# A change to a kernel

A Trainium2 kernel in raw Bass. Each change is traced through the code before it is run; then its result is given, and at the end why.

## The inputs

From the reference program:

~~~python
kernel_name = 'mk_macaron_d1_jaxref_r4_72dc9d'
~~~

The reference program's inputs, by name, type and shape:

~~~text
L0_attn_x: float32 [1, 4096, 256]
L0_attn_W_q: float32 [256, 1024]
L0_attn_W_k: float32 [256, 1024]
L0_attn_W_v: float32 [256, 1024]
L0_attn_W_gate: float32 [256, 1024]
L0_attn_b_gate: float32 [1024]
L0_attn_W_o: float32 [1024, 256]
L0_ffn_router_w: float32 [256, 8]
L0_ffn_router_b: float32 [8]
L0_ffn_w_c_fc: float32 [8, 256, 1024]
L0_ffn_b_c_fc: float32 [8, 1, 1024]
L0_ffn_w_gate: float32 [8, 256, 1024]
L0_ffn_b_gate: float32 [8, 1, 1024]
L0_ffn_w_c_proj: float32 [8, 1024, 256]
L0_ffn_b_c_proj: float32 [8, 1, 256]
~~~

## The kernel

This version passes the check below. Parts that the changes do not touch are left out, as marked.

~~~python
from contextlib import ExitStack
import concourse.bass as bass
from concourse import mybir
ALU = mybir.AluOpType
ACT = mybir.ActivationFunctionType
AX_X = mybir.AxisListType.X
F32 = mybir.dt.float32
F32R = mybir.dt.float32r
BF16 = mybir.dt.bfloat16
U32 = mybir.dt.uint32
P = 128
T = 4096
C = 256
KC = C // P
TILES = T // P
EPS = 1e-5
E = 8
TOPK = 2
HID = 1024
HJ = HID // P
CAP = int(1.2 * TOPK * T // E)
ROWS = E * CAP
# ... lines 23 to 25 left out
GROUPS = [(s, min(512, CAP - s)) for s in range(0, CAP, 512)]
GROUP_TILES = [[(o, min(P, n - o)) for o in range(0, n, P)] for _, n in GROUPS]
Y_TILES = sum(len(t) for t in GROUP_TILES)
NG = len(GROUPS)
UNITS = NG * HJ
HEADS = 16
DH = 64
NPAIR = HEADS * DH // P
SUPER = 4
NSUP = TILES // SUPER
SW = SUPER * P
# ... lines 37 to 43 left out
RING = 16
assert ROWS % CLEAR_ROWS == 0 and NG == 3 and Y_TILES % 2 == 0
class Steps:
    def __init__(self, eng, sem):
        self.eng, self.sem, self.base, self.n = eng, sem, 0, 0
    def after(self, ins):
        ins.then_inc(self.sem, 1)
        self.n += 1
        self.eng.wait_ge(self.sem, self.base + self.n)
    def loop(self, lo, hi, per, body):
        start = self.base + self.n
        with self.eng.Fori(lo, hi) as i:
            self.base, self.n = start + (i - lo) * per, 0
            body(i)
            assert self.n == per, (self.n, per)
        self.base, self.n = start + (hi - lo) * per, 0
def macaron(nc, x_in, w_q, w_k, w_v, w_gate, b_gate, w_o, router_w, router_b,
            w_fc, b_fc, w_g, b_g, w_proj, b_proj, out):
    with ExitStack() as ctx:
        def sb(name, shape, dt=F32):
            return ctx.enter_context(nc.sbuf_tensor(name, shape, dt))
        def sem(name):
            return ctx.enter_context(nc.semaphore(name))
        expert_in = nc.dram_tensor("expert_in", (ROWS, C), F32, kind="Internal").ap()
        expert_out = nc.dram_tensor("expert_out", (ROWS, C), F32, kind="Internal").ap()
        x = sb("x", [P, TILES, C])
        wide = sb("wide", [P, 8192])
        temp = sb("temp", [P, 2048])
        rows = sb("rows", [P, 1024])
        halves = sb("halves", [P, 32768], F32R)
        ident = sb("ident", [P, P])
        causal = sb("causal", [P, P], BF16)
        before = sb("before", [P, P], BF16)
# ... lines 77 to 79 left out
        router = sb("router", [P, KC, E])
        router_bias = sb("router_bias", [P, E])
        rstd = sb("rstd", [P, TILES])
        read_slot = sb("read_slot", [P, PICKS], U32)
        weight1 = sb("weight1", [P, TILES])
        weight2 = sb("weight2", [P, TILES])
# ... lines 86 to 88 left out
        stats = sb("stats", [P, TILES, 6])
# ... lines 90 to 93 left out
        def part(t, at, *dims):
            n = 1
            for d in dims:
                n *= d
            v = t[:, at:at + n]
            names = "abc"[:len(dims)]
            if len(dims) == 1:
                return v
            return v.rearrange(f"p ({' '.join(names)}) -> p {' '.join(names)}",
                               **{names[i]: dims[i] for i in range(1, len(dims))})
        xn = part(wide, 0, TILES, C)
        raw_fc = part(wide, 0, KC, HID)
        raw_g = part(wide, 2048, KC, HID)
        raw_proj = part(wide, 4096, HJ, C)
        xg = [part(wide, 6144, 4, C), part(wide, 7168, 4, C)]
        got = part(wide, 0, RING, TOPK, C)
# ... lines 110 to 116 stand in the diff
        s_hi = [part(halves, 12288 + 8192 * i, HJ, 512) for i in range(2)]
# ... lines 118 to 124 stand in the diff
        small = part(temp, 1536, 128)
        hot = part(temp, 1664, 256).bitcast(BF16)
        resume = part(temp, 0, 256).bitcast(BF16)
        top1, top2 = small[:, 0:32], small[:, 32:64]
        rank12 = small[:, 64:128]
        pos = part(temp, 256, PICKS)
        slot = part(temp, 320, PICKS)
        over = part(temp, 384, PICKS)
        ones = part(temp, 1984, P // 2).bitcast(BF16)
        write_slot = part(temp, 1920, PICKS).bitcast(U32)
        v_sb = part(wide, 0, SUPER, HEADS * DH)
        near = part(wide, 4096, SUPER, 2 * (HALF + 1)).rearrange("p a (h n) -> p a h n", h=2)
        far = part(wide, 4616, SUPER, 2 * (HALF + 1)).rearrange("p a (h n) -> p a h n", h=2)
# ... lines 138 to 153 stand in the diff
        consts_made = sem("consts_made")
        pool_steps = sem("pool_steps")
        zero_made = sem("zero_made")
        cleared = sem("cleared")
        bias_turned, bias_set = sem("bias_turned"), sem("bias_set")
        stats_made, x_settled = sem("stats_made"), sem("x_settled")
        dve_steps = sem("dve_steps")
        act_steps = sem("act_steps")
        var_made = sem("var_made")
        std_made = sem("std_made")
        xn_made, xn_kept = sem("xn_made"), sem("xn_kept")
        xn_turned = sem("xn_turned")
        xnt_copied = sem("xnt_copied")
        logits_done = sem("logits_done")
# ... lines 168 to 175 left out
        fc_hi_made, fc_split = sem("fc_hi_made"), sem("fc_split")
        proj_hi_made, proj_split = sem("proj_hi_made"), sem("proj_split")
        bias_loaded = sem("bias_loaded")
        xg_loaded = [sem("xg_loaded0"), sem("xg_loaded1")]
        xg_turned = sem("xg_turned")
# ... lines 181 to 185 left out
        s_hi_made, s_split = sem("s_hi_made"), sem("s_split")
        y_done = sem("y_done")
        y_copied = sem("y_copied")
# ... lines 189 to 195 stand in the diff
        z_done, qk_done = sem("z_done"), sem("qk_done")
        z_used, log_made, log_summed = sem("z_used"), sem("log_made"), sem("log_summed")
        near_made, far_made, qk_made = sem("near_made"), sem("far_made"), sem("qk_made")
# ... lines 199 to 206 left out
        def as_f32(ap):
            return ap.bitcast(F32)
        def passes(hi_lo_a, hi_lo_b):
            (ah, al), (bh, bl) = hi_lo_a, hi_lo_b
            return [(ah, bh), (ah, bl), (al, bh)]
# ... lines 212 to 217 stand in the diff
                             x_in[0, i * n * P:(i + 1) * n * P, :].rearrange(tok, p=P)).then_inc(x_loaded[i], 16)
            sp.wait_ge(zero_made, 1)
            for at in range(0, ROWS, CLEAR):
                n = min(CLEAR, ROWS - at) // CLEAR_ROWS
                sp.dma_start(expert_in[at:at + n * CLEAR_ROWS, :].rearrange("(p a) c -> p (a c)", a=CLEAR_ROWS),
                             as_f32(halves[0:n, 0:CLEAR_ROWS * C])).then_inc(cleared, 16)
            def load_rows(r, e, n):
                u = r * E + e
                sp.wait_ge(xg_turned, [u * NG, u * NG, u * NG + 1][n])
# ... lines 227 to 230 left out
                sp.dma_start(xg[buf][:, 0:full, :],
                             expert_in[bass.ds(at, full * P), :].rearrange(tok, p=P)).then_inc(xg_loaded[buf], 16)
                if m % P:
                    sp.dma_start(xg[buf][0:m % P, full, :],
                                 expert_in[bass.ds(at + full * P, m % P), :]).then_inc(xg_loaded[buf], 16)
            def stage_fc(r, e):
                sp.wait_ge(fc_split, (r * E + e) * 8)
                sp.dma_start(raw_fc, w_fc[e].rearrange("(a p) n -> p a n", p=P)).then_inc(fc_staged, 16)
                sp.dma_start(raw_g, w_g[e].rearrange("(a p) n -> p a n", p=P)).then_inc(fc_staged, 16)
            def stage_proj(r, e):
                sp.wait_ge(proj_split, (r * E + e) * 4)
                sp.dma_start(raw_proj, w_proj[e].rearrange("(a p) n -> p a n", p=P)).then_inc(proj_staged, 16)
            def load_bias(r, e):
                sp.dma_start(y_bias, b_proj[e].to_broadcast([P, C])).then_inc(bias_loaded, 16)
            def store_y(r, e, t):
                u = r * E + e
                sp.wait_ge(y_copied, u * Y_TILES + t + 1)
                n = t // 4 if t < 8 else 2
# ... lines 249 to 264 stand in the diff
                    load_bias(r, e + 1)
            for r in range(2):
                sp.wait_ge(scattered, (r + 1) * PICKS * 16)
                load_rows(r, 0, 0)
                stage_fc(r, 0)
                load_rows(r, 0, 1)
                stage_proj(r, 0)
                load_bias(r, 0)
# ... lines 273 to 284 stand in the diff
            sp.wait_ge(stored, TILES * 16)
        @block.gpsimd
        def _(pool):
            steps = Steps(pool, pool_steps)
            steps.after(nc.gpsimd.memset(ident[:], 0.0))
            steps.after(nc.gpsimd.memset(causal[:], 1.0))
            steps.after(nc.gpsimd.memset(before[:], 1.0))
            steps.after(nc.gpsimd.memset(head_of[:], 1.0))
            nc.gpsimd.affine_select(out=ident[:], in_=ident[:], compare_op=ALU.not_equal, fill=1.0, base=0,
# ... lines 294 to 296 left out
            nc.gpsimd.affine_select(out=before[:], in_=before[:], compare_op=ALU.is_gt, fill=0.0, base=0,
                                    pattern=[[1, P]], channel_multiplier=-1).then_inc(consts_made, 1)
            nc.gpsimd.affine_select(out=head_of[:, 0:1], in_=head_of[:, 0:1], compare_op=ALU.is_ge, fill=0.0,
                                    base=DH - 1, pattern=[[0, 1]], channel_multiplier=-1).then_inc(consts_made, 1)
            nc.gpsimd.affine_select(out=head_of[:, 1:2], in_=head_of[:, 1:2], compare_op=ALU.is_ge, fill=0.0,
                                    base=-DH, pattern=[[0, 1]], channel_multiplier=1).then_inc(consts_made, 1)
# ... lines 303 to 313 stand in the diff
                    pool.wait_ge(cleared, CLEARS * 16)
                for k in range(PICKS):
                    pool.indirect_dma_start(expert_in, bass.IndirectOffsetOnAxis(ap=write_slot[:, k:k + 1], axis=0),
                                            xn[:, k % TILES, :], None, bounds_check=ROWS - 1,
# ... lines 318 to 331 stand in the diff
            pe.wait_ge(small_loaded, 16 * 5)
# ... lines 333 to 351 stand in the diff
            def turn(r, e, n):
                u = r * E + e
                buf = n % 2
                pe.wait_ge(xg_loaded[buf], [u * 48 + 16, u * 16 + 16, u * 48 + 48][n])
                pe.wait_ge(xt_split, u * NG + n)
                for kc in range(KC):
                    for i, (o, m) in enumerate(GROUP_TILES[n]):
                        t = pe.transpose(bank[6 + kc][:, o:o + m], xg[buf][0:m, i, kc * P:(kc + 1) * P],
                                         ident[0:m, 0:m])
                t.then_inc(xg_turned, 1)
            def up(r, e, n, js):
                u = r * E + e
                buf, w = n % 2, GROUPS[n][1]
                if js[0] == 0:
                    pe.wait_ge(xt_split, u * NG + n + 1)
                    if n == 0:
                        pe.wait_ge(fc_split, u * 8 + 8)
                for j in js:
                    unit = n * HJ + j
                    b = unit % 2
                    if unit >= 2:
                        pe.wait_ge(hg_made, u * UNITS + unit - 1)
# ... lines 374 to 379 left out
            def down(r, e, n):
                u = r * E + e
                buf = n % 2
                pe.wait_ge(s_split, u * UNITS + (n + 1) * HJ)
                if n == 0:
                    pe.wait_ge(proj_split, u * 4 + 4)
# ... lines 386 to 409 left out
            def attention():
                def turn_x(s):
                    pe.wait_ge(xna_made, s * SUPER + SUPER)
# ... lines 413 to 422 left out
                def project_z(s, g):
                    project(2, wz, g).then_inc(z_done, 1)
                def project_qk(s, g):
                    project(0, wq, g)
                    project(1, wk, g).then_inc(qk_done, 1)
# ... lines 428 to 463 left out
                def outputs(s, g):
# ... lines 465 to 468 left out
                    for c in range(SUPER):
                        pe.wait_ge(state_ready, G * SUPER + c + 1)
# ... lines 471 to 478 left out
                def out_projection(s):
                    pe.wait_ge(ot_split, s * NPAIR + NPAIR)
                    for b in range(SUPER):
                        if b >= 2:
                            pe.wait_ge(wo_added, s * SUPER + b - 1)
# ... lines 484 to 488 left out
                def supertile(s, last):
                    for g in range(NPAIR):
                        G = s * NPAIR + g
                        if g + 1 < NPAIR:
                            pe.wait_ge(z_used, G + 1)
                            project_z(s, g + 1)
                        scores(s, g)
                        if g:
                            outputs(s, g - 1)
                        additions(s, g)
                        if g + 1 < NPAIR:
                            project_qk(s, g + 1)
                    if not last:
                        turn_x(s + 1)
                    outputs(s, NPAIR - 1)
                    if not last:
                        pe.wait_ge(xa_split, (s + 1) * KC + KC)
                        project_z(s + 1, 0)
                        project_qk(s + 1, 0)
                    out_projection(s)
                    if not last:
                        values(s + 1)
                        pe.wait_ge(wo_added, s * SUPER + SUPER)
                        pe.wait_ge(state_kept, s * NPAIR + NPAIR)
                pe.wait_ge(aw_split, 5)
                pe.wait_ge(att_cleared, ATT_CLEARS)
                turn_x(0)
                pe.wait_ge(xa_split, KC)
# ... lines 517 to 531 left out
        def _(act):
            def copy(o, i):
                return nc.scalar.activation(o, i, ACT.Copy)
            steps = Steps(act, act_steps)
            def deviation(n):
# ... lines 537 to 552 stand in the diff
                for kc in range(KC):
                    copy(xt_hi[buf][:, kc, 0:w], bank[6 + kc][:, 0:w]).then_inc(xt_hi_made, 1)
            def expert(r, e, last):
                u = r * E + e
                def gate(unit):
                    w, b, j = GROUPS[unit // HJ][1], unit % 2, unit % HJ
                    act.wait_ge(up_done, u * UNITS + unit + 1)
                    nc.scalar.activation(g_sb[b][:, 0:w], bank[2 + b][:, 0:w], ACT.Identity,
                                         bias=bias_now[:, j:j + 1]).then_inc(g_copied, 1)
                def silu(unit):
                    n, j, b = unit // HJ, unit % HJ, unit % 2
                    w = GROUPS[n][1]
                    act.wait_ge(hg_made, u * UNITS + unit + 1)
                    nc.scalar.activation(hg[b][:, 0:w], hg[b][:, 0:w], ACT.Silu).then_inc(silu_made, 1)
                    act.wait_ge(silu_made, u * UNITS + unit + 1)
                    copy(s_hi[n % 2][:, j, 0:w], hg[b][:, 0:w]).then_inc(s_hi_made, 1)
                act.wait_ge(bias_set, u + 1)
                gate(0)
                for unit in range(UNITS):
# ... lines 572 to 575 left out
                    if unit == 2 * HJ - 1:
                        gate(unit + 1)
                    if unit % HJ == HJ // 2 and unit // HJ + 1 < NG:
                        turned(r, e, unit // HJ + 1)
                    if 1 <= unit < 5:
                        k = 2 * (unit - 1)
                        act.wait_ge(proj_staged, u * 16 + 16)
                        copy(pr_hi[:, k:k + 2, :], raw_proj[:, k:k + 2, :]).then_inc(proj_hi_made, 1)
                if not last:
                    act.wait_ge(fc_staged, u * 32 + 64)
# ... lines 586 to 597 stand in the diff
                        copy(xa[0][:, kc, :], bank[kc][:]).then_inc(xa_hi_made, 1)
                def log_decay(s, g, first=False):
                    G = s * NPAIR + g
# ... lines 601 to 604 left out
                    z = bank[2][:].rearrange("p (a h n) -> p a h n", h=2, n=HALF)
# ... lines 606 to 615 left out
                def turned_keys(s, g):
                    act.wait_ge(k_turned, s * NPAIR + g + 1)
                    copy(kdt.rearrange("p a n -> p (a n)"), bank[6][:]).then_inc(kdt_copied, 1)
                def split_o(s, g):
                    act.wait_ge(o_done, s * NPAIR + g + 1)
                    copy(ot[0][:, g, :], bank[5][:]).then_inc(ot_hi_made, 1)
                def values(s):
                    for n in range(2 * SUPER):
                        act.wait_ge(v_done, s * 8 + n + 1)
                        copy(v_sb[:, n // 2, n % 2 * 512:n % 2 * 512 + 512], bank[5 + n % 2][:]).then_inc(v_copied, 1)
                def supertile(s, last):
                    for g in range(NPAIR):
                        if g + 1 < NPAIR:
                            log_decay(s, g + 1)
# ... lines 630 to 635 stand in the diff
                        split_x(s + 1)
                    split_o(s, NPAIR - 1)
                    if not last:
# ... lines 639 to 644 stand in the diff
                values(0)
                with act.Fori(0, NSUP - 1) as s:
# ... lines 647 to 653 stand in the diff
                    split_fc(r * E, k)
                turned(r, 0, 0)
                with act.Fori(0, E - 1) as e:
# ... lines 657 to 661 left out
        def _(dve):
            steps = Steps(dve, dve_steps)
            v = nc.vector
            v.memset(as_f32(halves[:, 0:CLEAR_ROWS * C]), 0.0).then_inc(zero_made, 1)
            dve.wait_ge(small_loaded, 16 * 5)
            dve.wait_ge(consts_made, CONSTS)
            for n, o in enumerate((bias_fc, bias_g, bias_gate)):
                dve.wait_ge(bias_turned, n + 1)
                steps.after(v.tensor_scalar(o[:], bank[n][:, 0:o.shape[1]], -1.0 if o is bias_gate else 1.0, None,
                                            ALU.mult))
            def tile_of(t, i):
# ... lines 673 to 689 stand in the diff
                return v.tensor_scalar(o, tile_of(x, i), tile_of(stats, i)[:, 1:2], rstd[:, bass.ds(i, 1)],
                                       ALU.subtract, ALU.mult)
            def over_experts(ap):
                return ap.unsqueeze(2).to_broadcast([P, TILES, E])
            def choose(r, scores, top, k):
                steps.after(v.tensor_reduce(top, scores, AX_X, ALU.max))
                steps.after(v.tensor_tensor(eq, scores, over_experts(top), ALU.is_equal))
                steps.after(v.tensor_tensor(eq, eq, rank[:].unsqueeze(1).to_broadcast([P, TILES, E]), ALU.mult))
                best = rank12[:, k * TILES:(k + 1) * TILES]
                steps.after(v.tensor_reduce(best, eq, AX_X, ALU.max))
                steps.after(v.tensor_tensor(eq, rank[:].unsqueeze(1).to_broadcast([P, TILES, E]),
                                            over_experts(best), ALU.is_equal))
# ... lines 702 to 714 stand in the diff
                flat = "p i e -> p (i e)"
                steps.after(v.memset(ones, 1.0))
                steps.after(v.scalar_tensor_tensor(logits.rearrange(flat), eq.rearrange(flat), -BIG,
                                                   logits.rearrange(flat), ALU.mult, ALU.add))
                choose(r, logits, top2, 1).then_inc(hot_made, 1)
                v.tensor_tensor(weight2[:], top2, top1, ALU.subtract).then_inc(gap_made, 1)
                steps.after(v.memset(resume, 1.0))
                steps.after(v.memset(resume.rearrange("p (e j) -> p e j", e=E)[:, :, 0:1], 0.0))
                dve.wait_ge(counted, r + 1)
                steps.after(v.tensor_tensor_scan(taken, resume, bank[4][:], 0.0, ALU.mult, ALU.add))
# ... lines 725 to 731 left out
                v.tensor_tensor(write_slot[:], over, pos, ALU.add).then_inc(slots_made, 1)
                steps.after(v.tensor_scalar(pos, pos, float(CAP - 1), None, ALU.min))
                steps.after(v.tensor_tensor(read_slot[:], pos, slot, ALU.add))
                dve.wait_ge(exp_made, r + 1)
                steps.after(v.tensor_scalar(weight1[:], weight2[:], 1.0, None, ALU.add))
                steps.after(v.reciprocal(weight1[:], weight1[:]))
                steps.after(v.scalar_tensor_tensor(weight2[:], weight2[:], 0.5, weight1[:], ALU.mult, ALU.mult))
                steps.after(v.tensor_scalar(weight1[:], weight1[:], 0.5, None, ALU.mult))
            def split_fc(done, k):
                raw, hi, lo = ((raw_fc, fc_hi, fc_lo), (raw_g, gw_hi, gw_lo))[k // 4]
# ... lines 742 to 747 stand in the diff
                    dve.wait_ge(xt_hi_made, ((r * E + e) * NG + n) * KC + kc + 1)
                    i = v.tensor_tensor(xt_lo[buf][:, kc, 0:w], bank[6 + kc][:, 0:w],
                                        as_f32(xt_hi[buf][:, kc, 0:w]), ALU.subtract)
                i.then_inc(xt_split, 1)
            def expert(r, e, last):
                u = r * E + e
                def product(unit):
                    w, b, col = GROUPS[unit // HJ][1], unit % 2, e * HJ + unit % HJ
                    dve.wait_ge(g_copied, u * UNITS + unit + 1)
                    if unit != 1:
                        dve.wait_ge(s_split, u * UNITS + max(unit - 1, 0))
                    v.scalar_tensor_tensor(hg[b][:, 0:w], bank[b][:, 0:w], bias_fc[:, bass.ds(col, 1)],
                                           g_sb[b][:, 0:w], ALU.add, ALU.mult).then_inc(hg_made, 1)
                def low(unit):
                    n, j, b = unit // HJ, unit % HJ, unit % 2
                    w, buf = GROUPS[n][1], n % 2
                    dve.wait_ge(s_hi_made, u * UNITS + unit + 1)
                    v.tensor_tensor(s_lo[buf][:, j, 0:w], hg[b][:, 0:w], as_f32(s_hi[buf][:, j, 0:w]),
                                    ALU.subtract).then_inc(s_split, 1)
                def project_low(k):
                    dve.wait_ge(proj_hi_made, u * 4 + k + 1)
                    at = (slice(None), slice(2 * k, 2 * k + 2), slice(None))
                    v.tensor_tensor(pr_lo[at], raw_proj[at], as_f32(pr_hi[at]), ALU.subtract).then_inc(proj_split, 1)
                def y_out(t):
# ... lines 772 to 775 left out
                    v.tensor_tensor(y_sb[0:m, t % 2, :], bank[4 + t % 2][0:m, 0:C], y_bias[0:m, :],
                                    ALU.add).then_inc(y_copied, 1)
# ... lines 778 to 780 left out
                for unit in range(UNITS):
# ... lines 782 to 786 left out
                    if unit and unit != 2 * HJ:
                        low(unit - 1)
                    if unit % HJ == HJ // 2 + 1 and unit // HJ + 1 < NG:
                        turned(r, e, unit // HJ + 1)
                    if 2 <= unit < 6:
                        project_low(unit - 2)
                low(UNITS - 1)
                for t in range(4, Y_TILES):
                    if not last and t < 8:
                        split_fc(u * 8 + 8, 2 * (t - 4))
# ... lines 797 to 826 stand in the diff
                    v.memset(t[:, :, 0, HALF:HALF + 1], 1.0).then_inc(att_cleared, 1)
                for h in range(2):
# ... lines 829 to 837 stand in the diff
                        v.tensor_tensor(xa[1][:, kc, :], bank[kc][:], as_f32(xa[0][:, kc, :]),
                                        ALU.subtract).then_inc(xa_split, 1)
                def sum_logs(s, g):
                    dve.wait_ge(log_made, s * NPAIR + g + 1)
                    for c in range(SUPER):
                        for gates in (far[:, c, 0, HALF - 1::-1], far[:, c, 1, 0:HALF]):
                            ins = v.tensor_tensor_scan(gates, gates, limit[:], 0.0, ALU.add, ALU.min)
                    ins.then_inc(log_summed, 1)
                def scaled(s, g):
                    G = s * NPAIR + g
# ... lines 848 to 856 left out
                    for o, i, w, part_, at in ((q, bq, far, lower, first), (q, bq, near, upper, second),
                                               (kd, bk, near, lower, first), (kd, bk, far, upper, second)):
                        ins = v.tensor_tensor(o[:, :, part_], i[:, :, part_], w[at], ALU.mult)
                    ins.then_inc(qk_made, 1)
                def mask(s, g):
# ... lines 862 to 865 left out
                    for h in range(2):
# ... lines 867 to 869 left out
                        ins = v.tensor_tensor(prob[h][upper, :, upper], sc[upper, :, upper],
                                              causal[upper, upper].unsqueeze(1).to_broadcast([HALF, SUPER, HALF]),
                                              ALU.mult)
                    ins.then_inc(prob_made, 1)
                def chain(s, g):
# ... lines 875 to 877 left out
                    for c in range(SUPER):
                        src = state[:, g, :] if c == 0 else state_sum[:]
                        two = "p (h n) -> p h n"
                        v.scalar_tensor_tensor(state_in[:, c, :].rearrange(two, h=2), src.rearrange(two, h=2),
                                               carry[:, g % 2, c:c + 1],
                                               head_of[:].unsqueeze(2).to_broadcast([P, 2, DH]),
                                               ALU.mult, ALU.mult).then_inc(state_ready, 1)
                        dve.wait_ge(state_ready, G * SUPER + c + 1)
                        steps.after(v.tensor_tensor(state_sum[:], bank[7][:, c * P:(c + 1) * P],
                                                    state_in[:, c, :], ALU.add))
                    v.tensor_scalar(state[:, g, :], state_sum[:], leave[:, g % 2:g % 2 + 1], None,
                                    ALU.mult).then_inc(state_kept, 1)
                    dve.wait_ge(state_kept, G + 1)
                def split_o(s, g):
                    dve.wait_ge(ot_hi_made, s * NPAIR + g + 1)
                    v.tensor_tensor(ot[1][:, g, :], bank[5][:], as_f32(ot[0][:, g, :]),
                                    ALU.subtract).then_inc(ot_split, 1)
                def add_output(s, b):
                    i = s * SUPER + b
                    dve.wait_ge(wo_done, i + 1)
                    v.tensor_tensor(tile_of(x, i), bank[3 + b % 2][:, 0:C], tile_of(x, i),
                                    ALU.add).then_inc(wo_added, 1)
                def supertile(s, last):
                    for g in range(NPAIR):
                        if g:
                            chain(s, g - 1)
                        if g + 1 < NPAIR:
                            sum_logs(s, g + 1)
# ... lines 906 to 913 stand in the diff
                    if not last:
                        split_x(s + 1)
                    split_o(s, NPAIR - 1)
                    if not last:
                        sum_logs(s + 1, 0)
                    add_output(s, 0)
                    add_output(s, 1)
                    if not last:
                        scaled(s + 1, 0)
                    add_output(s, 2)
                    add_output(s, 3)
                    for b in range(SUPER):
                        i = s * SUPER + b
# ... lines 927 to 944 stand in the diff
                turned(r, 0, 0)
                with dve.Fori(0, E - 1) as e:
                    expert(r, e, False)
# ... lines 948 to 954 stand in the diff
def kernel(**inputs):
    import numpy as _np
# ... lines 957 to 968 left out
~~~

## The check

Each version is built for the chip and then run in the instruction-level simulator with its race detector on. The run must end, and the outputs must be finite and agree with the reference within bounds. A version can fail by a data race, a semaphore race, a deadlock, NaN or inf, wrong values, a read of memory that it has not written, or a refusal by the build. The simulator fills memory that was never written with NaN and refuses most reads of bytes that still belong to an earlier tile. The race detector takes semaphore waits and drains, with what follows from them, as order. Queue order serves between TensorE's matmuls and transposes, except in the row-tile case below; on another engine it does not order a compute instruction's write after an earlier compute instruction's read, whatever the distance. It also counts as data races, when nothing orders them, two engines on one PSUM bank and 32-partition quadrant, reads included; two matmuls from different row tiles of one tiling mode into one bank and quadrant; and two Pool instructions in which different Q7 cores both read or both write the same 16 partitions, the cores being counted from each operand's start partition. A wait on an engine's compute instruction covers its earlier compute instructions. Most reads of SBUF or PSUM bytes last written under another tensor's name are refused, padding included.

## Change 1, to the kernel above

~~~diff
--- before.py
+++ after.py
@@ -110,7 +110,7 @@
         g_sb = [part(temp, 0, 512), part(temp, 512, 512)]
         hg = [part(temp, 1024, 512), part(temp, 1536, 512)]
         y_sb = part(rows, 0, 2, C)
-        xn_tile = part(rows, 0, 2, C)
+        xn_tile = part(rows, 0, SUPER, C)
         y_bias = part(rows, 512, C)
         fc_hi, fc_lo, gw_hi, gw_lo = (part(halves, 2048 * i, KC, HID) for i in range(4))
         pr_hi, pr_lo = (part(halves, 2048 * i, HJ, C) for i in (4, 5))
@@ -118,7 +118,7 @@
         s_lo = [part(halves, 16384 + 8192 * i, HJ, 512) for i in range(2)]
         xt_hi = [part(halves, 28672 + 2048 * i, KC, 512) for i in range(2)]
         xt_lo = [part(halves, 29696 + 2048 * i, KC, 512) for i in range(2)]
-        xnt = [part(temp, 0, KC, P), part(temp, 256, KC, P)]
+        xnt = part(temp, 1024, KC, SW)
         logits = part(temp, 512, TILES, E)
         eq = part(temp, 768, TILES, E)
         taken = part(temp, 1024, 512)
@@ -138,16 +138,19 @@
         qd = [part(wide, 5136, SUPER, P), part(wide, 5648, SUPER, P)]
         kd = part(wide, 6160, SUPER, P)
         prob = [part(wide, 6672, SUPER, P), part(wide, 7184, SUPER, P)]
+        stats_now = part(wide, 7696, SUPER, 6)
+        mean_now, var_now, rstd_now = (part(wide, 7720 + SUPER * i, SUPER) for i in range(3))
         kdt = part(temp, 0, SUPER, P)
         state_in = part(temp, 512, SUPER, P)
         state = part(temp, 1024, NPAIR, P)
         xna = part(rows, 0, SUPER, C)
-        raw_w = part(temp, 0, 2048)
+        raw_w = [part(wide, 2048 * i, 2048) for i in range(4)] + [part(temp, 0, 2048)]
         wq, wk, wz, wv = ([part(halves, 4096 * i, KC, 1024), part(halves, 4096 * i + 2048, KC, 1024)]
                           for i in range(4))
         wo = [part(halves, 16384, NPAIR, C), part(halves, 18432, NPAIR, C)]
         xa = [part(halves, 20480, KC, SW), part(halves, 21504, KC, SW)]
         ot = [part(halves, 22528, NPAIR, SW), part(halves, 26624, NPAIR, SW)]
+        got4 = part(halves, 30720, SUPER, TOPK, C).bitcast(F32)
         bank = [ctx.enter_context(nc.psum_tensor(f"bank{i}", [P, 512], F32)) for i in range(8)]
         x_loaded = [sem(f"x_loaded{i}") for i in range(4)]
         small_loaded = sem("small_loaded")
@@ -189,7 +192,9 @@
         y_stored = [sem("y_stored0"), sem("y_stored1")]
         rows_got = [sem(f"rows_got{i}") for i in range(RING)]
         row1_added, combined = sem("row1_added"), sem("combined")
-        aw_staged, aw_hi_made, aw_split = sem("aw_staged"), sem("aw_hi_made"), sem("aw_split")
+        aw_staged = [sem(f"aw_staged{i}") for i in range(5)]
+        aw_hi_made, aw_split = sem("aw_hi_made"), sem("aw_split")
+        stats4_made, var4_made, std4_made = sem("stats4_made"), sem("var4_made"), sem("std4_made")
         att_cleared = sem("att_cleared")
         xna_made, xna_turned = sem("xna_made"), sem("xna_turned")
         xa_hi_made, xa_split = sem("xa_hi_made"), sem("xa_split")
@@ -212,6 +217,11 @@
         tok = "(i p) c -> p i c"
         @block.sync
         def _(sp):
+            sp.dma_start(router[:], router_w.rearrange("(a p) e -> p a e", p=P)).then_inc(small_loaded, 16)
+            sp.dma_start(router_bias[:], router_b.rearrange("(a e) -> a e", a=1).to_broadcast([P, E])).then_inc(small_loaded, 16)
+            sp.dma_start(rows[0:E * HJ, 0:P], b_fc.rearrange("e a (j p) -> (e a j) p", p=P)).then_inc(small_loaded, 16)
+            sp.dma_start(rows[0:E * HJ, P:2 * P], b_g.rearrange("e a (j p) -> (e a j) p", p=P)).then_inc(small_loaded, 16)
+            sp.dma_start(rows[0:NPAIR, 2 * P:3 * P], b_gate.rearrange("(j p) -> j p", p=P)).then_inc(small_loaded, 16)
             for i in range(4):
                 n = TILES // 4
                 sp.dma_start(x[:, i * n:(i + 1) * n, :],
@@ -249,16 +259,28 @@
                 o, m = GROUP_TILES[n][t - 4 * n]
                 at = e * CAP + GROUPS[n][0] + o
                 sp.dma_start(expert_out[bass.ds(at, m), :], y_sb[0:m, t % 2, :]).then_inc(y_stored[t % 2], 16)
+            def stage_attention(n, *producer):
+                w = (w_q, w_k, w_gate, w_v, w_o)[n]
+                sp.wait_ge(*producer)
+                sp.dma_start(raw_w[n].rearrange("p (a n) -> p a n", a=w.shape[0] // P),
+                             w.rearrange("(a p) n -> p a n", p=P)).then_inc(aw_staged[n], 16)
             def expert(r, e, last):
                 load_rows(r, e, 2)
                 if not last:
                     stage_fc(r, e + 1)
                     stage_proj(r, e + 1)
+                elif r == 0:
+                    stage_attention(0, fc_split, E * 8)
+                    stage_attention(1, fc_split, E * 8)
+                    stage_attention(2, proj_split, E * 4)
+                    stage_attention(3, xg_turned, E * NG)
                 for t in range(4):
                     store_y(r, e, t)
                 if not last:
                     load_rows(r, e + 1, 0)
                     load_rows(r, e + 1, 1)
+                elif r == 0:
+                    stage_attention(4, s_split, E * UNITS)
                 for t in range(4, Y_TILES):
                     store_y(r, e, t)
                 if not last:
@@ -273,12 +295,6 @@
                 with sp.Fori(0, E - 1) as e:
                     expert(r, e, False)
                 expert(r, E - 1, True)
-                if r == 0:
-                    for n, w in enumerate((w_q, w_k, w_gate, w_v, w_o)):
-                        if n:
-                            sp.wait_ge(aw_split, n)
-                        sp.dma_start(raw_w.rearrange("p (a n) -> p a n", a=w.shape[0] // P),
-                                     w.rearrange("(a p) n -> p a n", p=P)).then_inc(aw_staged, 16)
             with sp.Fori(0, TILES) as i:
                 sp.wait_ge(combined, TILES + i + 1)
                 sp.dma_start(out[0, bass.ds(i * P, P), :], x[:, bass.ds(i, 1), :].rearrange("p a c -> p (a c)")).then_inc(stored, 16)
@@ -303,11 +319,6 @@
             nc.gpsimd.memset(limit[:], LIMIT).then_inc(consts_made, 1)
             nc.gpsimd.iota(rank[:], [[-1, E]], base=E, channel_multiplier=0,
                            allow_small_or_imprecise_dtypes=True).then_inc(consts_made, 1)
-            pool.dma_start(router[:], router_w.rearrange("(a p) e -> p a e", p=P)).then_inc(small_loaded, 16)
-            pool.dma_start(router_bias[:], router_b.rearrange("(a e) -> a e", a=1).to_broadcast([P, E])).then_inc(small_loaded, 16)
-            pool.dma_start(rows[0:E * HJ, 0:P], b_fc.rearrange("e a (j p) -> (e a j) p", p=P)).then_inc(small_loaded, 16)
-            pool.dma_start(rows[0:E * HJ, P:2 * P], b_g.rearrange("e a (j p) -> (e a j) p", p=P)).then_inc(small_loaded, 16)
-            pool.dma_start(rows[0:NPAIR, 2 * P:3 * P], b_gate.rearrange("(j p) -> j p", p=P)).then_inc(small_loaded, 16)
             for r in range(2):
                 pool.wait_ge(slots_made, r + 1)
                 if r == 0:
@@ -318,14 +329,15 @@
                                             oob_is_err=False).then_inc(scattered, 16)
                 for b in range(2):
                     pool.wait_ge(y_stored[b], (r + 1) * E * Y_TILES // 2 * 16)
+                ring, buffers = (SUPER, got4) if r == 0 else (RING, got)
                 for i in range(TILES):
-                    if i >= RING:
-                        pool.wait_ge(combined, r * TILES + i - RING + 1)
+                    if i >= ring:
+                        pool.wait_ge(combined, r * TILES + i - ring + 1)
                     for k in range(TOPK):
                         j = k * TILES + i
-                        pool.indirect_dma_start(got[:, i % RING, k, :], None, expert_out,
+                        pool.indirect_dma_start(buffers[:, i % ring, k, :], None, expert_out,
                                                 bass.IndirectOffsetOnAxis(ap=read_slot[:, j:j + 1], axis=0)
-                                                ).then_inc(rows_got[i % RING], 16)
+                                                ).then_inc(rows_got[i % ring], 16)
         @block.tensor
         def _(pe):
             pe.wait_ge(consts_made, CONSTS)
@@ -333,19 +345,19 @@
             for n, (k, at) in enumerate(((E * HJ, 0), (E * HJ, P), (NPAIR, 2 * P))):
                 pe.transpose(bank[n][:, 0:k], rows[0:k, at:at + P], ident[0:k, 0:k]).then_inc(bias_turned, 1)
             def route(r):
-                with pe.Fori(0, TILES // 2) as j:
-                    for b in range(2):
-                        pe.wait_ge(xn_made, r * TILES + j * 2 + b + 1)
+                with pe.Fori(0, NSUP) as s:
+                    pe.wait_ge(xn_made, (r * NSUP + s + 1) * SUPER)
+                    for kc in range(KC):
+                        for b in range(SUPER):
+                            m = pe.transpose(bank[kc][:, b * P:(b + 1) * P], xn_tile[:, b, kc * P:(kc + 1) * P],
+                                             ident[:])
+                    m.then_inc(xn_turned, 1)
+                    pe.wait_ge(xnt_copied, (r * NSUP + s + 1) * KC)
+                    for b in range(SUPER):
                         for kc in range(KC):
-                            m = pe.transpose(bank[b][:, kc * P:(kc + 1) * P],
-                                             xn_tile[:, b, kc * P:(kc + 1) * P], ident[:])
-                        m.then_inc(xn_turned, 1)
-                    for b in range(2):
-                        pe.wait_ge(xnt_copied, r * TILES + j * 2 + b + 1)
-                        for kc in range(KC):
-                            m = pe.matmul(bank[2][:, bass.ds((j * 2 + b) * E, E)], xnt[b][:, kc, :], router[:, kc, :],
-                                          start=(kc == 0), stop=(kc == KC - 1))
-                        m.then_inc(logits_done, 1)
+                            m = pe.matmul(bank[2][:, bass.ds((s * SUPER + b) * E, E)], xnt[:, kc, b * P:(b + 1) * P],
+                                          router[:, kc, :], start=(kc == 0), stop=(kc == KC - 1))
+                    m.then_inc(logits_done, 1)
                 pe.wait_ge(hot_made, r + 1)
                 pe.matmul(bank[3][:], before[:], hot, start=True, stop=True)
                 pe.matmul(bank[4][:], ones, hot, start=True, stop=True).then_inc(counted, 1)
@@ -537,16 +549,20 @@
                 act.wait_ge(var_made, n)
                 nc.scalar.activation(rstd[:], rstd[:], ACT.Sqrt).then_inc(std_made, 1)
             def route(r):
-                with act.Fori(0, TILES // 2) as j:
-                    for b in range(2):
-                        act.wait_ge(xn_turned, r * TILES + j * 2 + b + 1)
-                        copy(xnt[b].rearrange("p a n -> p (a n)"), bank[b][:, 0:C]).then_inc(xnt_copied, 1)
+                with act.Fori(0, NSUP) as s:
+                    act.wait_ge(xn_turned, r * NSUP + s + 1)
+                    for kc in range(KC):
+                        copy(xnt[:, kc, :], bank[kc][:]).then_inc(xnt_copied, 1)
                 act.wait_ge(gap_made, r + 1)
                 nc.scalar.activation(weight2[:], weight2[:], ACT.Exp).then_inc(exp_made, 1)
             def split_fc(u, k):
                 raw, hi = ((raw_fc, fc_hi), (raw_g, gw_hi))[k // 4]
                 at = (slice(None), k % 4 // 2, slice(k % 2 * 512, k % 2 * 512 + 512))
                 copy(hi[at], raw[at]).then_inc(fc_hi_made, 1)
+            def split_attention(n):
+                w = (wq, wk, wz, wv, wo)[n]
+                act.wait_ge(aw_staged[n], 16)
+                copy(w[0].rearrange("p a n -> p (a n)"), raw_w[n]).then_inc(aw_hi_made, 1)
             def turned(r, e, n):
                 w, buf = GROUPS[n][1], n % 2
                 act.wait_ge(xg_turned, (r * E + e) * NG + n + 1)
@@ -586,12 +602,16 @@
                     for k in range(8):
                         split_fc(u + 1, k)
                     turned(r, e + 1, 0)
+                elif r == 0:
+                    split_attention(0)
+                    split_attention(1)
             def attention():
                 act.wait_ge(y_done, E * Y_TILES)
-                for n, w in enumerate((wq, wk, wz, wv, wo)):
-                    act.wait_ge(aw_staged, 16 * (n + 1))
-                    copy(w[0].rearrange("p a n -> p (a n)"), raw_w).then_inc(aw_hi_made, 1)
-                deviation(2)
+                for n in range(2, 5):
+                    split_attention(n)
+                def deviation4(s):
+                    act.wait_ge(var4_made, s + 1)
+                    nc.scalar.activation(rstd_now, rstd_now, ACT.Sqrt).then_inc(std4_made, 1)
                 def split_x(s):
                     act.wait_ge(xna_turned, s + 1)
                     for kc in range(KC):
@@ -630,6 +650,8 @@
                         turned_keys(s, g)
                         if g + 1 < NPAIR:
                             decays(s, g + 1)
+                        if g == 3 and not last:
+                            deviation4(s + 1)
                         if g:
                             split_o(s, g - 1)
                     if not last:
@@ -639,6 +661,7 @@
                         log_decay(s + 1, 0)
                         decays(s + 1, 0)
                         values(s + 1)
+                deviation4(0)
                 split_x(0)
                 log_decay(0, 0, first=True)
                 decays(0, 0)
@@ -647,7 +670,7 @@
                     supertile(s, False)
                 supertile(NSUP - 1, True)
             for r in range(2):
-                deviation(2 * r + 1)
+                deviation(r + 1)
                 route(r)
                 act.wait_ge(fc_staged, r * E * 32 + 32)
                 for k in range(8):
@@ -673,17 +696,18 @@
                 return t[:, bass.ds(i, 1), :].rearrange("p a c -> p (a c)")
             def tile_stats(i):
                 return v.bn_stats(tile_of(stats, i), tile_of(x, i))
+            def variance(halves_of, mean, var, out_):
+                mean1, sq1, mean2, sq2 = (halves_of[:, :, n] for n in (1, 2, 4, 5))
+                steps.after(v.tensor_tensor(out_, mean1, mean2, ALU.subtract))
+                steps.after(v.tensor_tensor(out_, out_, out_, ALU.mult))
+                steps.after(v.tensor_tensor(var, sq1, sq2, ALU.add))
+                steps.after(v.tensor_scalar(var, var, 1.0 / C, EPS, ALU.mult, ALU.add))
+                steps.after(v.tensor_tensor(mean, mean1, mean2, ALU.add))
+                steps.after(v.tensor_scalar(mean, mean, 0.5, None, ALU.mult))
+                return v.scalar_tensor_tensor(out_, out_, 0.25, var, ALU.mult, ALU.add)
             def inverse_deviation(n):
                 dve.wait_ge(stats_made, n * TILES)
-                mean, var = stats[:, :, 1], stats[:, :, 2]
-                steps.after(v.tensor_tensor(rstd[:], stats[:, :, 1], stats[:, :, 4], ALU.subtract))
-                steps.after(v.tensor_tensor(rstd[:], rstd[:], rstd[:], ALU.mult))
-                steps.after(v.tensor_tensor(var, stats[:, :, 2], stats[:, :, 5], ALU.add))
-                steps.after(v.tensor_scalar(var, var, 1.0 / C, None, ALU.mult))
-                steps.after(v.scalar_tensor_tensor(var, rstd[:], 0.25, var, ALU.mult, ALU.add))
-                steps.after(v.tensor_tensor(mean, stats[:, :, 1], stats[:, :, 4], ALU.add))
-                steps.after(v.tensor_scalar(mean, mean, 0.5, None, ALU.mult))
-                v.tensor_scalar(rstd[:], var, EPS, None, ALU.add).then_inc(var_made, 1)
+                variance(stats, stats[:, :, 1], stats[:, :, 2], rstd[:]).then_inc(var_made, 1)
                 dve.wait_ge(std_made, n)
                 steps.after(v.reciprocal(rstd[:], rstd[:]))
             def normalised(o, i):
@@ -702,13 +726,13 @@
                 picks = hot.rearrange("p (e j) -> p j e", e=E)[:, k * TILES:(k + 1) * TILES, :]
                 return v.tensor_copy(picks, eq)
             def route(r):
-                with dve.Fori(0, TILES // 2) as j:
-                    dve.wait_ge(xn_turned, r * TILES + j * 2)
-                    for b in range(2):
-                        normalised(xn_tile[:, b, :], j * 2 + b).then_inc(xn_made, 1)
-                    for b in range(2):
-                        normalised(tile_of(xn, j * 2 + b), j * 2 + b).then_inc(xn_kept, 1)
-                dve.wait_ge(logits_done, (r + 1) * TILES)
+                with dve.Fori(0, NSUP) as s:
+                    for b in range(SUPER):
+                        normalised(xn_tile[:, b, :], s * SUPER + b).then_inc(xn_made, 1)
+                    for b in range(SUPER):
+                        normalised(tile_of(xn, s * SUPER + b), s * SUPER + b).then_inc(xn_kept, 1)
+                    dve.wait_ge(xn_turned, r * NSUP + s + 1)
+                dve.wait_ge(logits_done, (r + 1) * NSUP)
                 steps.after(v.tensor_tensor(logits, bank[2][:, 0:TILES * E].rearrange("p (i e) -> p i e", e=E),
                                             router_bias[:].unsqueeze(1).to_broadcast([P, TILES, E]), ALU.add))
                 steps.after(choose(r, logits, top1, 0))
@@ -742,6 +766,11 @@
                 at = (slice(None), k % 4 // 2, slice(k % 2 * 512, k % 2 * 512 + 512))
                 dve.wait_ge(fc_hi_made, done + k + 1)
                 v.tensor_tensor(lo[at], raw[at], as_f32(hi[at]), ALU.subtract).then_inc(fc_split, 1)
+            def split_attention(n):
+                w = (wq, wk, wz, wv, wo)[n]
+                dve.wait_ge(aw_hi_made, n + 1)
+                v.tensor_tensor(w[1].rearrange("p a n -> p (a n)"), raw_w[n],
+                                as_f32(w[0].rearrange("p a n -> p (a n)")), ALU.subtract).then_inc(aw_split, 1)
             def turned(r, e, n):
                 w, buf = GROUPS[n][1], n % 2
                 for kc in range(KC):
@@ -797,30 +826,27 @@
                         split_fc(u * 8 + 8, 2 * (t - 4) + 1)
                     if not last and t == 8:
                         turned(r, e + 1, 0)
+                    if last and r == 0 and t in (6, 8):
+                        split_attention((t - 6) // 2)
                     y_out(t)
-            def combine(r):
+            def add_rows(r, i, got_rows):
+                for k, w in enumerate((weight1, weight2)):
+                    ins = v.scalar_tensor_tensor(tile_of(x, i), got_rows[:, k, :], w[:, bass.ds(i, 1)],
+                                                 tile_of(x, i), ALU.mult, ALU.add)
+                    if k == 0:
+                        ins.then_inc(row1_added, 1)
+                        dve.wait_ge(row1_added, r * TILES + i + 1)
+                    else:
+                        ins.then_inc(combined, 1)
+            def combine_last():
                 with dve.Fori(0, TILES // RING) as o:
                     for b in range(RING):
-                        i = o * RING + b
-                        dve.wait_ge(rows_got[b], (r * (TILES // RING) + o + 1) * 32)
-                        for k, w in enumerate((weight1, weight2)):
-                            ins = v.scalar_tensor_tensor(tile_of(x, i), got[:, b, k, :], w[:, bass.ds(i, 1)],
-                                                         tile_of(x, i), ALU.mult, ALU.add)
-                            if k == 0:
-                                ins.then_inc(row1_added, 1)
-                                dve.wait_ge(row1_added, r * TILES + i + 1)
-                            else:
-                                ins.then_inc(combined, 1)
+                        before = TILES // SUPER if b < SUPER else 0
+                        dve.wait_ge(rows_got[b], (before + o + 1) * TOPK * 16)
+                        add_rows(1, o * RING + b, got[:, b, :, :])
             def attention():
-                for n, w in enumerate((wq, wk, wz, wv, wo)):
-                    dve.wait_ge(aw_hi_made, n + 1)
-                    v.tensor_tensor(w[1].rearrange("p a n -> p (a n)"), raw_w,
-                                    as_f32(w[0].rearrange("p a n -> p (a n)")), ALU.subtract).then_inc(aw_split, 1)
-                combine(0)
-                dve.wait_ge(combined, TILES)
-                with dve.Fori(0, TILES) as i:
-                    tile_stats(i).then_inc(stats_made, 1)
-                inverse_deviation(2)
+                for n in range(2, 5):
+                    split_attention(n)
                 dve.wait_ge(aw_split, 5)
                 v.memset(state, 0.0).then_inc(att_cleared, 1)
                 for t in (near, far):
@@ -829,9 +855,23 @@
                     v.memset(prob[h][HALF:P, :, 0:HALF], 0.0).then_inc(att_cleared, 1)
                 dve.wait_ge(att_cleared, ATT_CLEARS)
                 lower, upper = slice(0, HALF), slice(HALF, P)
+                def combine(s, b):
+                    dve.wait_ge(rows_got[b], (s + 1) * TOPK * 16)
+                    add_rows(0, s * SUPER + b, got4[:, b, :, :])
+                def statistics(s):
+                    for b in range(SUPER):
+                        i = s * SUPER + b
+                        dve.wait_ge(combined, i + 1)
+                        dve.sem_inc(x_settled, 1)
+                        v.bn_stats(stats_now[:, b, :], tile_of(x, i)).then_inc(stats4_made, 1)
+                    dve.wait_ge(stats4_made, s * SUPER + SUPER)
+                    variance(stats_now, mean_now, var_now, rstd_now).then_inc(var4_made, 1)
                 def normalise(s):
+                    dve.wait_ge(std4_made, s + 1)
+                    steps.after(v.reciprocal(rstd_now, rstd_now))
                     for b in range(SUPER):
-                        normalised(xna[:, b, :], s * SUPER + b).then_inc(xna_made, 1)
+                        v.tensor_scalar(xna[:, b, :], tile_of(x, s * SUPER + b), mean_now[:, b:b + 1],
+                                        rstd_now[:, b:b + 1], ALU.subtract, ALU.mult).then_inc(xna_made, 1)
                 def split_x(s):
                     for kc in range(KC):
                         dve.wait_ge(xa_hi_made, s * KC + kc + 1)
@@ -906,8 +946,14 @@
                         mask(s, g)
                         if g:
                             split_o(s, g - 1)
-                        if g == 2 and not last:
-                            normalise(s + 1)
+                        if not last:
+                            if g in (1, 2):
+                                combine(s + 1, 2 * g - 2)
+                                combine(s + 1, 2 * g - 1)
+                            elif g == 3:
+                                statistics(s + 1)
+                            elif g == 4:
+                                normalise(s + 1)
                         if g + 1 < NPAIR:
                             scaled(s, g + 1)
                     chain(s, NPAIR - 1)
@@ -927,18 +973,21 @@
                         dve.wait_ge(wo_added, i + 1)
                         dve.sem_inc(x_settled, 1)
                         tile_stats(i).then_inc(stats_made, 1)
+                for b in range(SUPER):
+                    combine(0, b)
+                statistics(0)
                 normalise(0)
                 split_x(0)
                 sum_logs(0, 0)
                 scaled(0, 0)
-                steps.loop(0, NSUP - 1, NPAIR * SUPER, lambda s: supertile(s, False))
+                steps.loop(0, NSUP - 1, NPAIR * SUPER + 7, lambda s: supertile(s, False))
                 supertile(NSUP - 1, True)
             for i in range(4):
                 dve.wait_ge(x_loaded[i], 16)
                 with dve.Fori(i * TILES // 4, (i + 1) * TILES // 4) as t:
                     tile_stats(t).then_inc(stats_made, 1)
             for r in range(2):
-                inverse_deviation(2 * r + 1)
+                inverse_deviation(r + 1)
                 route(r)
                 for k in range(8):
                     split_fc(r * E * 8, k)
@@ -948,7 +997,7 @@
                 expert(r, E - 1, True)
                 if r == 0:
                     attention()
-            combine(1)
+            combine_last()
 _INS = ["L0_attn_x", "L0_attn_W_q", "L0_attn_W_k", "L0_attn_W_v", "L0_attn_W_gate", "L0_attn_b_gate",
         "L0_attn_W_o", "L0_ffn_router_w", "L0_ffn_router_b", "L0_ffn_w_c_fc", "L0_ffn_b_c_fc",
         "L0_ffn_w_gate", "L0_ffn_b_gate", "L0_ffn_w_c_proj", "L0_ffn_b_c_proj"]
~~~

### Trace

1. Diff in order.
   - `xn_tile` grows to 4 tiles of `rows` (0–1023). `xnt` becomes `temp` 1024–2047.
   - `stats_now`, `mean_now`, `var_now`, `rstd_now` are new at `wide` 7696–7731. `raw_w` becomes five buffers. `got4` is new at `halves` 30720–32767.
   - `aw_staged` becomes five semaphores; `stats4_made`, `var4_made`, `std4_made` are new.
   - The five small loads move from `pool` to `sp`.
   - `stage_attention` runs inside the last expert of r=0; the old staging loop goes.
   - Pool gathers use a ring of 4 into `got4` for r=0.
   - PE, ACT and DVE `route` work by supertile on banks 0, 1 and 2.
   - ACT gets `split_attention` and `deviation4`; DVE gets `variance`, `split_attention`, `add_rows`, `combine_last`, `combine(s, b)` and `statistics`. The `steps.loop` count gains 7.

2. Small loads: do the counts still meet `small_loaded`, 16 * 5? Five DMAs add 16 each, and PE and DVE both wait for 80. `xn_tile` now covers the rows that held the gate bias (columns 256–383). DVE waits `bias_turned` 1, 2, 3 before `route`, so those transposes have read them.

3. `route`, s=0: DVE writes four `xn_tile` tiles, `xn_made` = 4. PE waits `(0+0+1)*4` = 4, transposes into banks 0 and 1 (4×128 = 512 columns each), `xn_turned` = 1. ACT copies both banks, `xnt_copied` = 2; PE waits 2, then does 8 matmuls into bank 2.
   - s=1: can ACT overwrite `xnt` while PE still reads it? ACT waits `xn_turned` 2, posted by a transpose queued after the matmuls of s=0; the wait covers them.
   - Can PE overwrite bank 0 under ACT's copy? It waited `xnt_copied` 2 first. DVE's rewrite of `xn_tile` waits `xn_turned` s+1.
   - s=7: `logits_done` = 8 = NSUP, which DVE awaits before writing `taken`, `small` and `hot` over `xnt`.

4. `variance` with `mean` aliasing `mean1` and `var` aliasing `sq1`: `mean1 - mean2` is taken before `mean` is written, and each in-place write is elementwise behind `steps.after`. The result is 0.25·d² + (sq1+sq2)/C + EPS, as before. `stats_made` reaches TILES, then 2·TILES, which fits n = r+1.

5. `stage_attention` 0 and 1 wait `fc_split` 64: 8 before the loop plus 7·8 equals 64, so `raw_fc` and `raw_g` are read. Number 2 waits `proj_split` 32, after the last `project_low`. Number 3 waits `xg_turned` 24, the last of 8·3 turns, so both `xg` buffers are free.
   - Could that wait hold back `store_y` 0–3 and jam the expert? DVE's `turned(r, e, 2)` falls at unit 13; the place of `y_out` 0–3 is in left-out lines, so that order is not settled here. `low` skips unit 16, which suggests that they stand there, after the turn.
   - Number 4 waits `s_split` 192, posted by `low(UNITS-1)`, before `y_out(4)`.

6. Early splits: ACT writes `wq` and `wk` over `fc_hi`…`gw_lo` after `gate(23)` waited the last `up_done`, hence after every up matmul. Non-last experts write the same bytes with `split_fc` at that point. DVE's two splits at t=6 and t=8 wait `aw_hi_made` 1 and 2, and those ACT copies need only staging DMAs already issued. `wz`, `wv` and `wo` wait `y_done` 80.

7. `got4`: `ot[1]` ends at 26624+4096 = 30720, so there is no overlap; `xt_hi[1]` and `xt_lo[1]` share the bytes but are finished once `y_stored` is complete. Pool tile 4 waits `combined` 1, so slot 0 has been read. `rows_got[0]` gets 32 per tile: `combine(s, 0)` waits (s+1)·32, and r=1 starts from 8·32, which `combine_last` adds.

8. Steps count: `variance` makes 6 `steps.after` and `normalise` one; 7 added to 32 gives 39 = `NPAIR * SUPER + 7`. The builder's assert holds.

9. Start of attention: DVE runs `combine(0, b)`, then `statistics(0)`, `var4_made` = 1. ACT `deviation4(0)` waits 1 and posts `std4_made` = 1. DVE `normalise(0)` waits 1. ACT reaches it with nothing else owed to DVE. This exchange completes.

10. Inside `supertile(0, False)`: can ACT's `deviation4(s + 1)` at g=3 be met where it stands?
    - ACT order at g=3: `log_decay`, `turned_keys(s, 3)`, `decays(s, 4)`, then `if g == 3 and not last: deviation4(s + 1)`, and only then `if g: split_o(s, g - 1)`, that is `split_o(0, 2)`.
    - `deviation4(1)` waits `var4_made` 2. The only second increment is the end of DVE's `statistics(1)`.
    - DVE order at g=3: `mask(s, 3)`, then `if g: split_o(s, g - 1)`, that is `split_o(0, 2)`, then `elif g == 3: statistics(s + 1)`.
    - DVE `split_o(0, 2)` begins with `dve.wait_ge(ot_hi_made, s * NPAIR + g + 1)` = 3.

11. Who can bring `ot_hi_made` to 3? Only ACT's `split_o` increments it: `split_o(0,0)` at g=1 gives 1 and `split_o(0,1)` at g=2 gives 2. The third is ACT `split_o(0, 2)`, behind `deviation4(1)`.
    - So ACT waits for `var4_made` 2, which sits behind DVE's wait for `ot_hi_made` 3, which sits behind ACT's wait. The Trainium skill gives each engine its own instruction stream, synchronised with the others only through semaphores, so neither engine steps over its wait.
    - Does an earlier increment of `var4_made` exist? `statistics(0)` gives exactly 1. Nothing else in the diff posts it, and the name is new, so no unchanged line can. The cycle is closed.

12. Would PE or Pool break it? PE posts `o_done`, which lets ACT's `split_o` run but not pass its own queue. Pool gathers for tiles 4–7 complete and DVE's `combine` at g=1 and 2 passes. Neither touches the two waits.

13. Remaining places: `stats_now` at 7696 starts where `prob[1]` ends (7184+512), and 7732 is below 8192. DVE's rewrite of `mean_now` follows the `xna_made` to `xa_hi_made` chain. These stay in order.

14. Weighing: the cross wait at g=3 of the first supertile is certain on every schedule. The places before it close, apart from the unseen `y_out` order, which would also be a hang. The forecast is that ACT and DVE stop on each other in supertile 0 and the run never ends.

Verdict before the run: it deadlocks (chance of passing: 3 in 100).

### Result

The version deadlocked.

~~~text
DeadlockException: Deadlock detected!
simulate(): machine quiescent with 43 timeline(s) still parked — deadlock:
  core 0 I-271: parked on SemWait { wait: SyncWait { sync_type: semaphore, id: 127, ant_name: Some("scattered"), wait_mode: sem_ge_imm, wait_value: Some(2048), wait_reg: None }, receive_overhead_ns: 0 }
  core 0 I-3033: parked on SemWait { wait: SyncWait { sync_type: semaphore, id: 190, ant_name: Some("qk_made"), wait_mode: sem_ge_reg, wait_value: None, wait_reg: Some("PE_tmp_3023") }, receive_overhead_ns: 29 }
  core 0 I-5963: parked on SemWait { wait: SyncWait { sync_type: semaphore, id: 176, ant_name: Some("var4_made"), wait_mode: sem_ge_reg, wait_value: None, wait_reg: Some("Activation_tmp_5960") }, receive_overhead_ns: 8 }
[cut]
~~~

## Trying a fix

Step 11 found this fault. The message's I-5963 is ACT's `deviation4(s + 1)`, parked on `var4_made`; DVE's matching `ot_hi_made` wait is not printed, as the message is cut. The repair must let ACT's `split_o(s, 2)` post before ACT waits for DVE's statistics; no other printed call of `deviation4` has this order.

~~~diff
--- before.py
+++ after.py
@@ -651,8 +651,8 @@
                         if g + 1 < NPAIR:
                             decays(s, g + 1)
+                        if g:
+                            split_o(s, g - 1)
                         if g == 3 and not last:
                             deviation4(s + 1)
-                        if g:
-                            split_o(s, g - 1)
                     if not last:
                         split_x(s + 1)
~~~

ACT now posts `ot_hi_made` for g=2 before waiting on `var4_made`, matching DVE's order of `split_o`, `statistics`, then `normalise` at g=4. DVE's `scaled(s, 4)` can use the `decays(s, 4)` already issued. No count or buffer changes. The remaining risk is a race or wrong value in the later supertiles or in r=1, which the deadlock kept from running; the printed waits there look complete. Chance of passing: 83 in 100.

The patched version passed the check.

The pass confirms that ACT and DVE no longer stop on each other and that the later supertiles and the second round, which the deadlock hid, meet the check; the patched version was not run on a chip. It does not prove each other hunk of the change alone. The patch cures the fault by exchanging two blocks of ACT's queue. It adds no wait and gives up no part of the change. The try's "must" is too strict: placing DVE's `statistics(s + 1)` ahead of its `split_o(s, g - 1)` at g=3 would break this cycle as well, since either order lets one side post first. The printed code shows no other place to mend.

## Why change 1 failed

The order of lines in the code decides the case: an engine does not pass a wait in its own stream.

Before the change ACT had no wait for a variance inside a supertile. `deviation(2)` and `inverse_deviation(2)` met once, ahead of `split_x(0)` on both queues, so DVE needed no increment from ACT's `split_o` before it posted that variance.

A chip would hang too (not run): the Trainium skill's page on the big picture gives each engine its own instruction stream, synchronised only through semaphores.

The trace in hindsight. The forecast was right, and by the real cause. Steps 10 and 11 decided it, and the pass of the patched version bears them out.

Step 2 misleads by its "now": "`xn_tile` now covers the rows that held the gate bias". The old `part(rows, 0, 2, C)` already covered columns 0–511, hence 256–383; the new part is 512–1023, of which `y_bias` holds 512–767. Its closing line, the `bias_turned` waits, stands.

Step 5 rested on left-out lines for the place of `y_out` 0–3. The first result settles that doubt: SP is parked on `scattered` 2048, past the whole first round, and ACT is inside attention. The counts 24, 32, 64, 80, 192 and 39 hold on recount.

To carry over. When a change inserts a cross-engine exchange into two queues that already exchange semaphores, write both queues' order around the insertion and check that each new wait stands after the increments that its producer needs first.
